# A change to a kernel

A Trainium2 kernel in raw Bass. Each change is traced through the code before it is run; then its result is given, and at the end why.

## The inputs

From the reference program:

~~~python
kernel_name = 'mk_adj_preln_d2_adj_r2_287347'
_drawn_inputs = setup_inputs
def setup_inputs(seed: int=0):
    np.random.seed(seed)
    _w = jnp.asarray
    def _rec_inputs():
        import jax
        import jax.numpy as jnp
        _gk = jax.random.key(seed)
        x = -0.0005207 + 1.001 * jax.random.normal(jax.random.fold_in(_gk, 1), (4096, 128), jnp.float32)
        _w = (1.0 + jnp.arange(4096, dtype=jnp.float32)) ** (-0.5)
        _w = _w / _w.mean()
        _pij = jnp.clip(0.000488281 * _w[:, None] * _w[None, :], 0.0, 1.0)
        _a = jax.random.uniform(jax.random.fold_in(_gk, 2), (4096, 4096)) < _pij
        _af = _a.astype(jnp.float32)
        adj = _af
        return (x, adj)
    x, adj = _rec_inputs()
    def _L0_gnn_setup():
        import jax, jax.numpy as jnp
        import numpy as np
        NEG_INF = -9000000000000000.0
        NEG_SLOPE = 0.2
        key = jax.random.key(seed)
        k1, k2, k3, k4 = jax.random.split(key, 4)
        N, d_in, d_out = (4096, 128, 128)
        x = jax.random.normal(k1, (N, d_in), dtype=jnp.float32)
        adj = jax.random.randint(k2, (N, N), 0, 2).astype(jnp.float32)
        W = jax.random.normal(k3, (d_in, d_out), dtype=jnp.float32) * (1.0 / np.sqrt(d_in))
        a = jax.random.normal(k4, (2 * d_out,), dtype=jnp.float32) * (1.0 / np.sqrt(2 * d_out))
        return {'x': x, 'adj': adj, 'W': W, 'a': a}
    _L0_gnn_all = _L0_gnn_setup()
    _L0_gnn_in = {k: v for k, v in _L0_gnn_all.items() if k in ('W', 'a')}
    del _L0_gnn_all
    def _L1_gnn_setup():
        import jax, jax.numpy as jnp
        import numpy as np
        N = 4096
        D = 128
        CUTOFF = 1.0
        MU = 1.0
        SIGMA = 0.5
        def sensitivity(r, mu, sigma):
            return jnp.exp(-(1.0 / r - 1.0 / mu) ** 2 / (2.0 * sigma * sigma))
        key = jax.random.key(seed)
        k_z, k_d, k_w = jax.random.split(key, 3)
        z = jax.random.normal(k_z, (N, D), dtype=jnp.float32)
        dist_matrix = jax.random.uniform(k_d, (N, N), dtype=jnp.float32) * 2.0 + 0.05
        W = jax.random.normal(k_w, (D, D), dtype=jnp.float32)
        B = jnp.zeros((D,), dtype=jnp.float32)
        return {'z': z, 'dist_matrix': dist_matrix, 'W': W, 'B': B}
    _L1_gnn_all = _L1_gnn_setup()
    _L1_gnn_in = {k: v for k, v in _L1_gnn_all.items() if k in ('W', 'B')}
    del _L1_gnn_all
    return {'x': x, 'adj': adj, 'L0_gnn_W': _L0_gnn_in['W'], 'L0_gnn_a': _L0_gnn_in['a'], 'L1_gnn_W': _L1_gnn_in['W'], 'L1_gnn_B': _L1_gnn_in['B']}
def setup_inputs(seed=0):
    import zlib
    import numpy as np
    out = dict(_drawn_inputs(seed))
    spreads = {'L1_gnn_B': (0.0, 0.1)}
    factors = {}
    for name, (base, spread) in spreads.items():
        noise = np.random.default_rng([zlib.crc32(name.encode()), seed]).standard_normal(out[name].shape)
        drawn = base * np.exp(spread * noise) if base else spread * noise
        out[name] = jnp.asarray(drawn.astype(out[name].dtype))
    for name, factor in factors.items():
        out[name] = (out[name] * factor).astype(out[name].dtype)
    return out
~~~

## The kernel

This version passes the check below. Parts that the changes do not touch are left out, as marked.

~~~python
import concourse.bass as bass
from concourse import mybir
from contextlib import ExitStack
REDUCE_MAX = bass.bass_isa.ReduceOp.max
N, D, P = 4096, 128, 128
NB = N // P
SG = 4
HR = N // SG
KB = HR // P
CC = 4
CW = N // CC
HK = 4
CHUNKS = SG * CC * 2
# ... lines 14 to 16 left out
QA, AA, ONE, WH, SS, DD, TW = 0, 1, 2, 3, 131, 132, 133
# ... lines 18 to 24 left out
TINY = 1.0e-30
EPS = 1e-5
SLOPE = 0.2
RANGE = 20.0
MASKED = -3.0e38
BELOW_ONE = 1.0 - 2.0 ** -24
EDGE = 4096.0
TAKEN = -1.0
SKIPPED = 8192.0
GE = 8
RING_GROUPS = 4
LANES = 16
# ... lines 37 to 43 stand in the diff
    for i in range(1, n):
        at = int((low + (high - low) * i / n) ** 2) // 8 * 8
        if all(abs(at - b) >= 16 for b in bounds):
            bounds.add(at)
    bounds = sorted(bounds)
    return [(lo // BW, lo % BW, lo % BW + hi - lo) for lo, hi in zip(bounds, bounds[1:])]
SEGMENTS = [segments(n) for n in (21, 14, 11, 10)]
def chunk(i):
    s = i // (2 * CC)
    first = 1 if s == 0 else s
    return s, (first + i % (2 * CC) // 2) % CC, i % 2
def is_diagonal(i):
    s, c, _ = chunk(i)
    return s == c
def column_step(s):
    return next(n for n in range(CC * s, CC * s + CC) if chunk(2 * n)[1] == 0)
PIECES = [((0, 1, 2, 3), 32, 16, 32), ((4, 5, 6, 7), 24, 16, 16), ((8, 9, 10, 11), 24, 8, 32),
          ((12, 13, 14), 16, 8, 16), ((15,), 8, 0, 16)]
SUPER_OF_PIECE = [steps[0] // CC for steps, _, _, _ in PIECES]
# ... lines 63 to 76 left out
MAX_LANE = max(LANE_SLOTS)
MAX_SLOTS = max(slots for _, slots, _, _ in PIECES)
MERGE_COL, SHARED_COL = 64, 192
def half_at(t):
    return t % 2 * (KB // 2) + t // 2
def piece_segments(n):
    s = SUPER_OF_PIECE[n]
    columns = {chunk(2 * step)[1] for step in PIECES[n][0]}
    return [x for x in SEGMENTS[s] if x[0] // 2 in columns]
NCAND = max(len(piece_segments(n)) for n in range(len(PIECES))) * 8
DVE_CHECKED = [0, 1, 2, 4, 6, 10, 11, 14, 18, 20, 23, 27]
ACT_CHECKED = [i for i in range(CHUNKS) if i not in DVE_CHECKED]
# ... lines 89 to 94 stand in the diff
DECODE_SHARED_AT = {10: 0, 18: 1, 26: 2}
QUAD_SCORES_AT, PAIR_SCORES_AT = 2, 4
HUB_ORDER = [2, 3, 4, 5, 6, 7, 0, 1]
HUB_AT = {6: [0], 7: [1], 9: [2, 3], 10: [4], 11: [5, 6], 12: [7]}
# ... lines 99 to 108 stand in the diff
EPILOGUE_AT = {20: 0, 28: 1}
OWN_WEIGHTS_AT = {8: 0, 17: 1, 25: 2, CHUNKS: 3}
ADD_OWN_AT = {13: 0, 21: 1, 30: 2}
def gnn_program(nc, x, adj, w0, a0, w1, b1, out):
    fp32, bf16, fp8, i32, u32 = (mybir.dt.float32, mybir.dt.bfloat16, mybir.dt.float8e4, mybir.dt.int32,
                                 mybir.dt.uint32)
    ALU, ACT, AX = mybir.AluOpType, mybir.ActivationFunctionType, mybir.AxisListType
    adj_chunks = adj.rearrange("(s h k p) (c n) -> s c h p k n", s=SG, h=2, k=HK, p=P, n=CW)
    adj_tiles = adj.rearrange("(s p k) n -> s k p n", p=P, k=KB)
    x_octants = x.rearrange("(s p h k) d -> s h p k d", s=SG, p=P, h=2, k=HK)
    out_supers = out.rearrange("(s p k) d -> s p k d", s=SG, p=P, k=KB)
    out_tiles = out.rearrange("(s p k) d -> s k p d", p=P, k=KB)
# ... lines 121 to 123 left out
    with ctx:
        def sb(name, shape, dt=fp32):
            return ctx.enter_context(nc.sbuf_tensor(name, shape, dt))
        def sem(name):
            return ctx.enter_context(nc.semaphore(name))
        ring = sb("adj_ring", [P, AR, HK * CW])
# ... lines 130 to 133 left out
        whe = sb("whe", [P, NB, TW])
# ... lines 135 to 144 left out
        trash_a = sb("trash_a", [P, HK * CW], fp8)
# ... lines 146 to 194 left out
        r_quad = sb("r_quad", [P, 2, KB * 32])
        r_pair = sb("r_pair", [P, 2, HK * 32])
        shared_slots = sb("shared_slots", [32, 32])
        shared_i = sb("shared_i", [P, KB], i32)
        shared_empty = sb("shared_empty", [P, KB], i32)
        shared_lane = sb("shared_lane", [P, KB], i32)
        shared_column = sb("shared_column", [P, KB], i32)
        shared_index = sb("shared_index", [P, 2, KB], i32)
        shared_on = sb("shared_on", [P, 2, KB, KB, HK])
        edge_w = sb("edge_w", [P, GE, KB])
        full = sb("full", [P, len(PIECES), 3])
        bad_v = sb("bad_v", [P, NVC])
# ... lines 207 to 213 stand in the diff
        ends_all = sb("ends_all", [P, 4])
# ... lines 215 to 221 stand in the diff
        top_s = sb("top_s", [P, 1])
        top_l = sb("top_l", [P, 1])
        neg_top = sb("neg_top", [P, 1])
        den = sb("den", [P, 1])
        ring_hi = ring[:, :, :].bitcast(bf16).rearrange("p r (n two) -> p r n two", two=2)[:, :, :, 1]
        bits = bits_i[:, :, :, :].bitcast(fp32)
        w0T = hub_w[:, 0, 0, :]
        s_by_bit = hub_w[:, 1, :, :].rearrange("p b i -> p (b i)")[:, 0:NB * KB]
        hub_rows = hub_w[:, 0, :, :].rearrange("p b i -> p (b i)")[:, 0:E1]
        trash_v = summed[:, :, :].bitcast(fp8).rearrange("p k n -> p (k n)")[:, 0:HK * CW]
        general_mem = spread[:, :, :, :].rearrange("p b e l -> p (b e l)")
        ones, w1_sb, b1_sb, x1_tile, h2, h2T = (general_mem[:, n * D:(n + 1) * D] for n in range(6))
# ... lines 234 to 250 left out
        def diagonal_of(i):
            slot = ring[:, i % AR, :]
            return bass.AP(slot.tensor, slot.offset + i % 2 * HK * P, [list(slot.ap[0]), [CW + P, HK], [1, P]])
        bank = [ctx.enter_context(nc.psum_tensor(f"bank{n}", [P, 512], fp32)) for n in range(8)]
# ... lines 255 to 260 left out
        w_loaded, a_loaded, hub_whe_loaded = sem("w_loaded"), sem("a_loaded"), sem("hub_whe_loaded")
        x_loaded = [sem(f"x_loaded{o}") for o in range(XO)]
        adj_ready = [sem(f"adj_ready{c}") for c in range(AR)]
        small_set, ident_set, mask_step, masks_set, code_set, tail_set = (
            sem(n) for n in ("small_set", "ident_set", "mask_step", "masks_set", "code_set", "tail_set"))
        w0T_done, w0T_copied, wa_done, wa_copied = (
            sem(n) for n in ("w0T_done", "w0T_copied", "wa_done", "wa_copied"))
        stats_set, moments_set, std_set, rstd_set, shift_set, hn_done, hT_done, hT_copied = (
            sem(n) for n in ("stats_set", "moments_set", "std_set", "rstd_set", "shift_set", "hn_done", "hT_done", "hT_copied"))
        whe_done, whe_copied = sem("whe_done"), sem("whe_copied")
        ends_step, ends_reduced, dmax_set, end_max_set, a_set, qa_set, sd_set, pair_done, self_set = (
            sem(n) for n in ("ends_step", "ends_reduced", "dmax_set", "end_max_set", "a_set", "qa_set", "sd_set",
                             "pair_done", "self_set"))
        s_by_bit_set, s_slots_done, r_slots_set, r_rows_done, r_rows_set = (
            sem(n) for n in ("s_by_bit_set", "s_slots_done", "r_slots_set", "r_rows_done", "r_rows_set"))
        checked_v, signed, checked_a, diag_cleared, diag_clean, packed, scanned = (
            sem(n) for n in ("checked_v", "signed", "checked_a", "diag_cleared", "diag_clean", "packed", "scanned"))
        hub_turned, hub_kept, r_hub_set, hub_scaled, hub_w_set, hub_added, hub_rows_set, hub_spread = (
            sem(n) for n in ("hub_turned", "hub_kept", "r_hub_set", "hub_scaled", "hub_w_set", "hub_added", "hub_rows_set",
                             "hub_spread"))
        col_turned, col_scaled, hub_square_clear, col_w_set, col_added = (
            sem(n) for n in ("col_turned", "col_scaled", "hub_square_clear", "col_w_set", "col_added"))
        picked, removed, full_seen, placed_set, words_done, decode_step, index_set, bits_set, table_stored = (
            sem(n) for n in ("picked", "removed", "full_seen", "placed_set", "words_done", "decode_step", "index_set", "bits_set",
                             "table_stored"))
        gathered = [sem(f"gathered{g}") for g in range(RING_GROUPS)]
        last_gathered = [sem(f"last_gathered{e}") for e in range(LAST_TURNS)]
        part_weighed, part_masked = sem("part_weighed"), sem("part_masked")
        weight_step, spread_set, scattered, acc_read, epilogue_step, stored = (
            sem(n) for n in ("weight_step", "spread_set", "scattered", "acc_read", "epilogue_step",
                             "stored"))
        part_spread, part_scattered, part_inverse, part_finished, own_w_set, own_added = (
            sem(n) for n in ("part_spread", "part_scattered", "part_inverse", "part_finished", "own_w_set", "own_added"))
        shared_set, s_by_quad_set, quads_done, r_quad_set, merged, shared_cand_set, shared_picked, shared_removed = (
            sem(n) for n in ("shared_set", "s_by_quad_set", "quads_done", "r_quad_set", "merged", "shared_cand_set",
                             "shared_picked", "shared_removed"))
# ... lines 297 to 303 stand in the diff
            sem(n) for n in ("g0_vec", "g0_exp", "g0_tr", "g0_ev", "g0_mm", "g0_std", "g0_h2tr",
                             "g0_h2T", "g0_msg"))
        g1_loaded, g1_vec, g1_act, g1_tr, g1_ev, g1_mm, g1_row_free = (
            sem(n) for n in ("g1_loaded", "g1_vec", "g1_act", "g1_tr", "g1_ev", "g1_mm", "g1_row_free"))
        def gathered_upto(g):
            return 16 * sum(ROWS_OF_GROUP[m] for m in range(g % RING_GROUPS, g + 1, RING_GROUPS))
        block = ctx.enter_context(nc.Block())
        @block.sync
        def _(sp):
            def load_chunk(i):
                s, c, h = chunk(i)
                sp.dma_start(ring[:, i % AR, :].rearrange("p (k n) -> p k n", k=HK),
# ... lines 316 to 323 left out
            for i in range(AR, CHUNKS):
# ... lines 325 to 330 left out
                if old in DVE_CHECKED:
                    sp.wait_ge(checked_v, DVE_CHECKED.index(old) + 1)
                else:
                    sp.wait_ge(checked_a, ACT_CHECKED.index(old) + 1)
# ... lines 335 to 341 left out
            sp.wait_ge(flag_set, 1)
            general = sp.value_load(flag[0:1, 0:1])
# ... lines 344 to 376 left out
        def _(pool):
# ... lines 378 to 381 left out
            nc.gpsimd.tensor_scalar(offdiag[:, :], ident[:, :], -1.0, 1.0, ALU.mult, ALU.add).then_inc(code_set, 1)
# ... lines 383 to 398 left out
            for b in range(N // BW):
                nc.gpsimd.memset(code_w[64:128, b, :], float(BW * b // 64)).then_inc(code_set, 1)
# ... lines 401 to 405 left out
            nc.gpsimd.memset(whe[:, :, ONE], 1.0).then_inc(tail_set, 1)
# ... lines 407 to 413 left out
            for s in range(SG):
                pool.dma_start(table_supers[s], whe[:, s * KB:(s + 1) * KB, :]).then_inc(table_stored, 16)
            pool.wait_ge(table_stored, 16 * SG)
            pool.dma_start(hub_whe[:, :], table[0:P, :]).then_inc(hub_whe_loaded, 16)
            for g in range(GROUPS):
                n = PIECE_OF_GROUP[g]
                if IS_SHARED[g]:
                    pool.wait_ge(shared_index_set, n + 1)
                elif g == FIRST_GROUP[n]:
                    pool.wait_ge(index_set, n + 1)
                if g < RING_GROUPS:
                    pool.wait_ge(whe_done, 2 * XO)
                else:
                    pool.wait_ge(scattered, g - RING_GROUPS + 1)
                for t in range(ROWS_OF_GROUP[g]):
                    at = (g - FIRST_GROUP[n]) * GE + t
                    row_of = shared_index[:, n % 2, t:t + 1] if IS_SHARED[g] else index[:, n % 3, at:at + 1]
                    pool.indirect_dma_start(
                        out=rows[:, g % RING_GROUPS * GE + t, :], out_offset=None, in_=table,
# ... lines 433 to 438 stand in the diff
            pe.wait_ge(w_loaded, 16)
            nc.tensor.transpose(bank[7][:, 0:D], w0_sb[:, 0:D], ident[:, :]).then_inc(w0T_done, 1)
            pe.wait_ge(w0T_copied, 1)
            pe.wait_ge(a_loaded, 16)
            nc.tensor.matmul(bank[6][:, 0:2], w0T, a_sb[:, :], start=True, stop=True).then_inc(wa_done, 1)
            def transpose_h(n):
                pe.wait_ge(hn_done, n + 1)
                if n >= 2:
                    pe.wait_ge(hT_copied, n - 1)
                for b in range(4):
                    last = nc.tensor.transpose(bank[4 + n % 2][:, b * P:(b + 1) * P],
                                               hn_block(4 * n + b), ident[:, :])
# ... lines 451 to 461 left out
            def turn_hub(i):
# ... lines 463 to 466 left out
                columns = ring_hi[:, i % AR, 0:CW].rearrange("p (m b) -> p b m", b=KB)
# ... lines 468 to 472 left out
            def turn_columns(i):
# ... lines 474 to 485 left out
                for k in range(HK):
                    if s + h + k:
                        last = nc.tensor.matmul(to[:, k * P:(k + 1) * P], ring_hi[:, i % AR, k * CW:k * CW + P],
                                                ident_bf[:, :], start=True, stop=True, skip_group_check=True)
                last.then_inc(col_turned, 1)
            def pack(i):
# ... lines 492 to 498 left out
                if i in CLEANED:
                    pe.wait_ge(diag_clean, CLEANED.index(i) + 1)
                ks = [k for k in range(h * HK, (h + 1) * HK) if s or k]
                for half in range(2):
# ... lines 503 to 508 left out
                    for k in ks:
                        row_at = k % HK * CW + half * BW
                        own = k * P - half * BW
                        if i in CLEANED and 0 <= own < BW:
# ... lines 513 to 528 left out
            def row_scores(s, half):
# ... lines 530 to 542 left out
                for b in range(4):
                    nb = KB * s + 4 * half + b
                    last = nc.tensor.transpose(to[:, b * P:(b + 1) * P], whe[:, nb, SS:SS + 1].broadcast_to([P, P]),
                                               ident[:, :])
                last.then_inc(r_rows_done, 1)
            def hub_group(m):
# ... lines 549 to 551 left out
                for b in range(4):
                    last = nc.tensor.matmul(bank[7][:, 0:E1], hub_w[:, m % 2, b, :],
                                            whe[:, 4 * HUB_ORDER[m] + b, ONE:ONE + E1],
                                            start=(m + b == 0), stop=(m + b == XO + 2))
                last.then_inc(hub_added, 1)
            def place(n):
                to = bank[4] if n == 0 else bank[7]
                if n == 0:
                    pe.wait_ge(hub_kept, 2 * CC)
                elif n == 2:
                    pe.wait_ge(r_rows_set, 2 * SG)
                elif n == 4:
                    pe.wait_ge(shared_on_set, n)
                else:
                    pe.wait_ge(col_w_set, 2 * SUPER_OF_PIECE[n] + 2)
                pe.wait_ge(picked, sum(ROUNDS[:n + 1]))
                pe.wait_ge(shared_set, 7)
                for q in range(HK):
                    at = MERGE_COL + q * REST[n]
                    last = nc.tensor.matmul(to[0:32, at:at + REST[n]], own_lane[:, q, :],
                                            slots[:, LANE_SLOTS[n]:LANE_SLOTS[n] + REST[n]],
                                            start=True, stop=True, skip_group_check=True)
                last.then_inc(merged, 1)
                if LANE_GROUPS[n]:
                    pe.wait_ge(placed_set, n + 1)
                    for g in range(LANE_GROUPS[n]):
                        last = nc.tensor.matmul(to[:, g * GE:(g + 1) * GE], placed[:, g, :], turn_of_p[:, :],
                                                start=True, stop=True, skip_group_check=True)
                    last.then_inc(words_done, 1)
# ... lines 581 to 596 left out
            def add_columns(s):
# ... lines 598 to 607 left out
                for t in range(KB):
                    last = nc.tensor.matmul(acc_of(t), weights[:, t, :], hub_whe[:, ONE:ONE + E1], start=(t % 3 == 0),
                                            stop=True, skip_group_check=True)
                last.then_inc(col_added, 1)
            def add_own(s):
                pe.wait_ge(own_w_set, s + 1)
                for t in range(KB):
                    last = nc.tensor.matmul(acc_of(t), own_w[:, t, :], whe[:, s * KB + t, ONE:ONE + E1], start=False,
                                            stop=True, skip_group_check=True)
                last.then_inc(own_added, 1)
            def scatter_turn(g, t):
                whole = ROWS_OF_GROUP[g] == GE
                turn = t if whole else t // 2
                at = t if whole else half_at(t)
                return nc.tensor.matmul(acc_of(t), spread[:, g % 2, at * KB:(at + 1) * KB, :],
                                        rows[:, g % RING_GROUPS * GE + turn, ONE:ONE + E1], start=False, stop=True,
                                        skip_group_check=True)
            def scatter(g):
                pe.wait_ge(gathered[g % RING_GROUPS], gathered_upto(g))
                pe.wait_ge(spread_set, g + 1)
                for t in range(KB):
                    last = scatter_turn(g, t)
# ... lines 630 to 637 stand in the diff
                pe.wait_ge(part_spread, e + 1)
                for t in (2 * e, 2 * e + 1):
                    last = scatter_turn(GROUPS - 1, t)
                last.then_inc(part_scattered, 1)
            def spread_hub():
                pe.wait_ge(hub_rows_set, 1)
                where = ident[:, :].rearrange("p (m t) -> p t m", t=KB)
                for t in range(KB):
                    last = nc.tensor.matmul(acc_of(t)[0:P // KB, :], where[:, t, :], hub_rows, start=False,
                                            stop=True, skip_group_check=True)
                last.then_inc(hub_spread, 1)
            transpose_h(0)
# ... lines 650 to 659 left out
            for i in range(CHUNKS):
# ... lines 661 to 671 left out
                if i in PLACE_AT:
                    place(PLACE_AT[i])
                for m in HUB_AT.get(i - 1, ()):
                    hub_group(m)
                if i == SPREAD_HUB_AT:
                    spread_hub()
                if i in ADD_COLUMNS_AT:
                    add_columns(ADD_COLUMNS_AT[i])
                if i == PLACE_LATE_AT:
                    place(3)
                if i in ADD_OWN_AT:
                    add_own(ADD_OWN_AT[i])
                if i in SCATTER_AT:
                    scatter(SCATTER_AT[i])
                if i in PLACE_SHARED_AT:
# ... lines 687 to 692 stand in the diff
            add_columns(SG - 1)
            add_own(SG - 1)
            scatter(8)
            scatter(9)
            scatter_last(0)
            scatter_last(1)
            scatter_last(2)
            scatter_last(3)
            count_bad()
            def general_transposes(tr, ev, t):
                for n in range(8):
                    if n >= 4:
# ... lines 705 to 710 left out
            pe.wait_ge(flag_set, 1)
            general = pe.value_load(flag[0:1, 0:1])
            with pe.If(general != 0):
# ... lines 714 to 721 left out
                with pe.Fori(0, NB) as t:
# ... lines 723 to 725 left out
                    for jb in range(NB):
                        last = nc.tensor.matmul(bank[4][:, 0:D], g_wT[:, jb * P:(jb + 1) * P], whe[:, jb, WH:WH + D],
# ... lines 728 to 744 left out
        def _(act):
# ... lines 746 to 767 left out
            def copy_projection(n):
                for half in range(2):
                    act.wait_ge(whe_done, 2 * n + half + 1)
                    nb = 4 * n + 2 * half
                    nc.scalar.activation(whe[:, nb:nb + 2, WH:TW],
                                         bank[6 + half][:, 0:2 * (D + 2)].rearrange("p (b n) -> p b n", b=2),
                                         ACT.Copy).then_inc(whe_copied, 1)
            def keep_hub(i):
                c = chunk(i)[1]
                for half in range(2):
                    act.wait_ge(hub_turned, i + half + 1)
                    nc.scalar.activation(hub_mask[:, KB * c + 4 * half:KB * c + 4 * half + 4, :],
                                         bank[4 + half][:, :].rearrange("p (b i) -> p b i", b=4),
                                         ACT.Copy, saturate=False).then_inc(hub_kept, 1)
            def check(i):
                n = ACT_CHECKED.index(i)
                act.wait_ge(adj_ready[i % AR], (i // AR + 1) * 16)
                if n >= 1:
                    act.wait_ge(checked_a, n)
# ... lines 787 to 792 stand in the diff
                act.wait_ge(r_rows_done, 2 * s + half + 1)
                if s:
                    act.wait_ge(col_scaled, s)
                    act.wait_ge(r_hub_set, 1)
                source = bank[4 + half] if s == 0 else bank[5 + half] if s == 1 else bank[7]
                nc.scalar.activation(r_rows[:, 4 * half:4 * half + 4, :],
                                     source[:, :].rearrange("p (b i) -> p b i", b=4), ACT.Exp,
                                     scale=-(1 - SLOPE)).then_inc(r_rows_set, 1)
            def own_weights(s):
                act.wait_ge(self_set, 1)
                if s:
                    act.wait_ge(own_added, s)
# ... lines 805 to 821 left out
            row_weights(0, 0)
            row_weights(0, 1)
            act.wait_ge(dmax_set, 1)
            nc.scalar.activation(whe[:, :, AA], whe[:, :, DD], ACT.Exp, bias=neg_dmax[:, :]).then_inc(a_set, 1)
            nc.scalar.activation(whe[:, :, QA], whe[:, :, DD], ACT.Exp, scale=SLOPE, bias=neg_dmax[:, :]).then_inc(qa_set, 1)
# ... lines 827 to 831 left out
            for i in range(CHUNKS):
                for s, half in ROW_WEIGHTS_AT.get(i, ()):
                    row_weights(s, half)
# ... lines 835 to 852 left out
                if i in ACT_CHECKED:
                    check(i)
# ... lines 855 to 861 left out
            act.wait_ge(flag_set, 1)
            general = act.value_load(flag[0:1, 0:1])
# ... lines 864 to 885 left out
        def _(dve):
            def mask(ins, n):
                ins.then_inc(mask_step, 1)
                dve.wait_ge(mask_step, n)
            mask(nc.vector.memset(iota[:, 0:1], 0.0), 1)
            for n in range(7):
                w = 1 << n
                mask(nc.vector.tensor_scalar(iota[:, w:2 * w], iota[:, 0:w], float(w), None, ALU.add), 2 + n)
# ... lines 894 to 897 left out
            mask(nc.vector.tensor_tensor(part_of[:, :], part_mod[:, 0:1], quarter_of[:, :], ALU.add), 14)
            nc.vector.tensor_scalar(ident[:, :], iota[:, :], part_of[:, :], None, ALU.is_equal).then_inc(ident_set, 1)
            dve.wait_ge(ident_set, 1)
            nc.vector.tensor_reduce(lane_of_p[:, :], ident[:, :].rearrange("p (l j) -> p l j", j=KB), AX.X,
                                    ALU.add).then_inc(mask_step, 1)
            nc.vector.tensor_reduce(turn_of_p[:, :], ident[:, :].rearrange("p (l j) -> p j l", j=KB), AX.X,
                                    ALU.add).then_inc(mask_step, 1)
            nc.vector.tensor_reduce(bit_of_m[:, :], ident[:, :].rearrange("p (k l) -> p k l", k=KB), AX.X,
                                    ALU.add).then_inc(mask_step, 1)
            nc.vector.tensor_reduce(lane_of_m[:, :], ident[:, :].rearrange("p (k l) -> p l k", k=KB), AX.X,
                                    ALU.add).then_inc(mask_step, 1)
# ... lines 909 to 929 left out
            def check(i):
                n = DVE_CHECKED.index(i)
                dve.wait_ge(adj_ready[i % AR], (i // AR + 1) * 16)
                if n:
                    dve.wait_ge(checked_v, n)
                nc.vector.scalar_tensor_tensor(trash_v, ring[:, i % AR, :], 1.0, ring[:, i % AR, :],
                                               ALU.is_ge, ALU.not_equal,
                                               accum_out=bad_v[:, n:n + 1], saturate=False).then_inc(checked_v, 1)
            def clear_diagonal(i):
                dve.wait_ge(checked_v, DVE_CHECKED.index(i) + 1)
# ... lines 940 to 943 left out
            def clean_diagonal(i):
                dve.wait_ge(adj_ready[i % AR], (i // AR + 1) * 16)
                dve.wait_ge(code_set, 1)
                if i >= 8:
                    dve.wait_ge(packed, i - 7 if i % 2 == 0 else i - 7)
                nc.vector.tensor_tensor(clean[:, i % 2, :, :], diagonal_of(i),
                                        offdiag[:, :].rearrange("p (o n) -> p o n", o=1).broadcast_to([P, HK, P]),
                                        ALU.mult).then_inc(diag_clean, 1)
# ... lines 952 to 963 left out
            def pick(n):
# ... lines 965 to 973 left out
                nc.vector.tensor_reduce(full[:, n, 0:1], cand[:, 0:w].rearrange("p (g e) -> p g e", e=8)[:, :, 7],
                                        AX.X, ALU.max)
# ... lines 976 to 994 left out
            def pick_shared(n):
# ... lines 996 to 1002 left out
                nc.vector.tensor_tensor(shared_cand[:, 0:w].rearrange("p (q r) -> p q r", q=HK),
                                        source[0:32, MERGE_COL:MERGE_COL + w].rearrange("p (q r) -> p q r", q=HK),
                                        iota[0:32, 0:HK].rearrange("p (q o) -> p q o", o=1).broadcast_to([32, HK, REST[n]]),
                                        ALU.add).then_inc(shared_cand_set, 1)
# ... lines 1007 to 1027 left out
            def decode_shared(n):
                w = TURNS[n]
                source = (bank[4] if n == 0 else bank[7])[:, SHARED_COL:SHARED_COL + w]
                def step(ins):
                    ins.then_inc(shared_step, 1)
# ... lines 1033 to 1037 left out
                step(nc.vector.tensor_scalar(shared_empty[:, 0:w], source, HK * EDGE, SKIPPED, ALU.is_lt, ALU.mult))
# ... lines 1039 to 1053 left out
                step(nc.vector.tensor_tensor(
                    lane_is[:, 0:w, :], shared_lane[:, 0:w].rearrange("p (e o) -> p e o", o=1).broadcast_to([P, w, HK]),
                    lane_number[:, :].rearrange("p (o q) -> p o q", o=1).broadcast_to([P, w, HK]), ALU.is_equal))
# ... lines 1057 to 1064 left out
            def decode(n):
# ... lines 1066 to 1072 left out
                nc.vector.tensor_scalar(empty_i[:, 0:w], source[:, 0:w], EDGE, SKIPPED, ALU.is_lt,
# ... lines 1074 to 1166 left out
            def hub(m):
# ... lines 1168 to 1172 left out
                dve.wait_ge(hub_kept, 2 * (next(i for i in range(0, 2 * CC, 2) if chunk(i)[1] == n // 2) // 2) + n % 2 + 1)
                if m >= 2:
                    dve.wait_ge(hub_added, m - 1)
                for b in range(4):
                    nb = 4 * n + b
                    last = nc.vector.tensor_scalar(hub_w[:, m % 2, b, :], r_hub[:, :], whe[:, nb, QA:QA + 1],
                                                   whe[:, nb, AA:AA + 1], ALU.mult, ALU.max)
# ... lines 1180 to 1206 left out
            def epilogue(s):
# ... lines 1208 to 1215 left out
                for n, (lo, hi) in enumerate(LAST_PARTS):
                    dve.wait_ge(epilogue_step, 3 * s + n + 1)
                    for t in range(lo, hi):
                        own = x_sb[:, s * KB + t, :]
                        last = nc.vector.scalar_tensor_tensor(own, acc_of(t)[:, 1:E1], rden[:, t:t + 1], own, ALU.mult,
                                                              ALU.add)
                last.then_inc(acc_read, 1)
            def finish_last(n):
# ... lines 1224 to 1230 left out
                for t in range(lo, hi):
                    own = x_sb[:, (SG - 1) * KB + t, :]
                    last = nc.vector.scalar_tensor_tensor(own, acc_of(t)[:, 1:E1], rden[:, t:t + 1], own, ALU.mult, ALU.add)
                last.then_inc(part_finished, 1)
            def judge_early():
                def verdict(ins, n):
                    ins.then_inc(verdict_step, 1)
                    dve.wait_ge(verdict_step, n)
                dve.wait_ge(checked_v, NVC)
                dve.wait_ge(full_seen, len(PIECES))
                dve.wait_ge(shared_seen, len(PIECES))
                dve.wait_ge(end_max_set, 1)
                nc.vector.tensor_reduce(verdicts[:, 1:2], bad_v[:, :], AX.X, ALU.max).then_inc(verdict_step, 1)
                verdict(nc.vector.tensor_reduce(verdicts[:, 2:3], full[:, :, :].rearrange("p s n -> p (s n)"), AX.X, ALU.max), 2)
                verdict(nc.vector.tensor_scalar(verdicts[:, 1:2], verdicts[:, 1:2], 0.0, None, ALU.is_le), 3)
                verdict(nc.vector.tensor_scalar(verdicts[:, 2:3], verdicts[:, 2:3], EDGE, verdicts[:, 1:2],
# ... lines 1247 to 1265 stand in the diff
            moments(1)
            dve.wait_ge(wa_done, 1)
            nc.vector.tensor_copy(w0_sb[:, D:D + 2], bank[6][:, 0:2]).then_inc(wa_copied, 1)
            moments(2)
            for o in range(XO):
                deviation_inverse(o)
                if o + MOMENTS_AHEAD < XO:
                    moments(o + MOMENTS_AHEAD)
            for i in range(2):
                check(i)
            nc.vector.tensor_reduce(kq_of_m[:, :, :], ident[:, :].rearrange("p (k q c) -> p k c q", k=KB, q=HK), AX.X,
                                    ALU.add).then_inc(shared_set, 1)
            nc.vector.tensor_reduce(quad_of_m[:, :], lane_of_m[:, :].rearrange("p (q c) -> p q c", q=HK), AX.X,
                                    ALU.add).then_inc(mask_step, 1)
            nc.vector.tensor_reduce(quad_of_e[:, :], ident[:, :].rearrange("p (q j) -> p q j", q=HK), AX.X,
                                    ALU.add).then_inc(shared_set, 1)
            nc.vector.tensor_reduce(hq_of_e[:, :], ident[:, :].rearrange("p (x j) -> p x j", x=2 * HK), AX.X,
                                    ALU.add).then_inc(mask_step, 1)
            nc.vector.tensor_reduce(quad_of_tq[:, :], ident[0:32, 0:32].rearrange("p (t q) -> p q t", q=HK), AX.X,
                                    ALU.add).then_inc(mask_step, 1)
            nc.vector.tensor_reduce(turn_of_tq[:, :], ident[0:32, 0:32].rearrange("p (t q) -> p t q", q=HK), AX.X,
                                    ALU.add).then_inc(shared_set, 1)
            nc.vector.tensor_reduce(pair_of_tq[:, :], ident[0:32, 0:32].rearrange("p (u x) -> p x u", u=HK), AX.X,
                                    ALU.add).then_inc(mask_step, 1)
            nc.vector.tensor_reduce(half_of_tq[:, :], ident[0:32, 0:32].rearrange("p (u x) -> p u x", u=HK), AX.X,
                                    ALU.add).then_inc(shared_set, 1)
            nc.vector.tensor_scalar(own_lane[:, :, :].rearrange("p c (t q) -> p c t q", t=KB),
                                    ident[:, :].rearrange("p (q c t) -> p c t q", q=HK, c=HK), float(HK), None,
# ... lines 1294 to 1304 left out
            for n, (col, op, neg) in enumerate(((DD, ALU.max, False), (DD, ALU.min, True),
                                                (SS, ALU.max, False), (SS, ALU.min, True))):
                nc.vector.tensor_reduce(ends[:, n:n + 1], whe[:, :, col], AX.X, op, negate=neg).then_inc(ends_step, 1)
            nc.vector.tensor_tensor(sd_sum[:, :], whe[:, :, SS], whe[:, :, DD], ALU.add).then_inc(sd_set, 1)
            nc.vector.tensor_tensor(s_by_bit.rearrange("p (n k) -> p n k", k=KB),
                                    whe[:, :, SS:SS + 1].broadcast_to([P, NB, KB]),
                                    bit_of_m[:, :].rearrange("p (o k) -> p o k", o=1).broadcast_to([P, NB, KB]),
                                    ALU.mult).then_inc(s_by_bit_set, 1)
            dve.wait_ge(shared_set, 7)
            nc.vector.tensor_tensor(s_by_quad.rearrange("p (n x) -> p n x", x=32),
                                    whe[:, :, SS:SS + 1].broadcast_to([P, NB, 32]),
                                    kq_of_m[:, :, :].rearrange("p (o k) c -> p o (k c)", o=1).broadcast_to([P, NB, 32]),
                                    ALU.mult).then_inc(s_by_quad_set, 1)
            dve.wait_ge(ends_reduced, 1)
# ... lines 1319 to 1327 stand in the diff
                if i == 5:
                    dve.wait_ge(pair_done, 1)
                    dve.wait_ge(a_set, 1)
                    nc.vector.scalar_tensor_tensor(w_self[:, :], pair_ii[:, :], 1.0, whe[:, :, AA], ALU.max,
                                                   ALU.mult).then_inc(self_set, 1)
                    dve.wait_ge(r_rows_set, 2)
                    dve.wait_ge(s_slots_done, 1)
                    nc.vector.tensor_copy(r_hub[:, :].rearrange("p (l t) -> p l t", t=KB),
                                          r_rows[:, :, 0:LANES].rearrange("p t l -> p l t")).then_inc(r_hub_set, 1)
                    dve.wait_ge(self_set, 1)
                if i in DECODE_AT:
                    decode(DECODE_AT[i])
                    pick_shared(DECODE_AT[i])
                if i in DECODE_SHARED_AT:
                    decode_shared(DECODE_SHARED_AT[i])
                if chunk(i - 1)[1] == 0:
                    column(i - 1)
                if i in SCAN_AT:
# ... lines 1346 to 1351 stand in the diff
                    weigh(WEIGH_AT[i])
                if i in EPILOGUE_AT:
                    epilogue(EPILOGUE_AT[i])
            decode_shared(3)
# ... lines 1356 to 1364 stand in the diff
            weigh_last(1)
# ... lines 1366 to 1372 stand in the diff
            dve.wait_ge(flag_set, 1)
            general = dve.value_load(flag[0:1, 0:1])
            with dve.If(general != 0):
                nc.vector.memset(ones, 1.0).then_inc(g_ones, 1)
                for n in range(8):
                    if n >= 1:
                        dve.wait_ge(g_drow, n)
                    nc.vector.tensor_tensor(g_diag_d.rearrange("p (k i) -> p k i", k=GB),
                                            ident[:, :].rearrange("p (o i) -> p o i", o=1).broadcast_to([P, GB, P]),
                                            whe[:, GB * n:GB * (n + 1), DD:DD + 1].broadcast_to([P, GB, P]),
                                            ALU.mult).then_inc(g_diag, 1)
                dve.wait_ge(g_drow_set, 8)
                dve.wait_ge(g_b1, 16)
                dve.wait_ge(g_x, 16 * XO)
                with dve.Fori(0, NB) as t:
                    def step(ins, n):
                        ins.then_inc(g0_vec, 1)
# ... lines 1390 to 1396 left out
                    step(nc.vector.tensor_tensor(g_score, g_score, row, ALU.add), 3)
                    step(nc.vector.tensor_scalar(s_tile[:, :], whe[:, bass.ds(t, 1), SS], 1.0, None, ALU.mult), 4)
                    step(nc.vector.tensor_reduce(top[:, :], g_score, AX.X, ALU.max), 5)
                    step(nc.vector.tensor_scalar(g_score, g_score, s_tile[:, :], None, ALU.add), 6)
                    step(nc.vector.scalar_tensor_tensor(g_score, g_score, SLOPE, g_score, ALU.mult, ALU.max), 7)
                    step(nc.vector.tensor_tensor(top_s[:, :], top[:, :], s_tile[:, :], ALU.add), 8)
# ... lines 1403 to 1408 left out
                    step(nc.vector.scalar_tensor_tensor(x1_tile, bank[4][:, 0:D], rden[:, 0:1],
                                                        x_sb[:, bass.ds(t, 1), :], ALU.mult, ALU.add), 12)
# ... lines 1411 to 1418 left out
                    step(nc.vector.tensor_tensor(msg[:, bass.ds(t, 1), :], bank[6][:, 0:D], b1_sb, ALU.add), 18)
                with dve.Fori(0, NB) as t:
                    def step(ins, n):
                        ins.then_inc(g1_vec, 1)
                        dve.wait_ge(g1_vec, G1_STEPS * t + n)
                    dve.wait_ge(g1_loaded, t * 16 + 16)
                    step(nc.vector.tensor_scalar(g_wT, g_adj, 0.0, TINY, ALU.is_equal, ALU.mult), 1)
                    step(nc.vector.tensor_tensor(g_weight, g_adj, g_wT, ALU.add), 2)
# ... lines 1427 to 1431 left out
                    for c in range(SG):
                        columns = slice(c * HR, (c + 1) * HR)
                        last = nc.vector.scalar_tensor_tensor(
                            g_weight[:, columns].rearrange("p (k q) -> p k q", k=KB),
                            g_adj[:, columns].rearrange("p (q k) -> p k q", k=KB), 1.0,
                            g_score[:, columns].rearrange("p (k q) -> p k q", k=KB), ALU.is_lt, ALU.mult)
# ... lines 1438 to 1440 left out
                    step(nc.vector.tensor_tensor(g_out, bank[4][:, 0:D], x_sb[:, bass.ds(t, 1), :],
                                                 ALU.add), 6)
# ... lines 1443 to 1456 left out
~~~

## The check

Each version is built for the chip and then run in the instruction-level simulator with its race detector on. The run must end, and the outputs must be finite and agree with the reference within bounds. A version can fail by a data race, a semaphore race, a deadlock, NaN or inf, wrong values, a read of memory that it has not written, or a refusal by the build. The simulator fills memory that was never written with NaN and refuses most reads of bytes that still belong to an earlier tile. The race detector takes semaphore waits and drains, with what follows from them, as order. Queue order serves between TensorE's matmuls and transposes, except in the row-tile case below; on another engine it does not order a compute instruction's write after an earlier compute instruction's read, whatever the distance. It also counts as data races, when nothing orders them, two engines on one PSUM bank and 32-partition quadrant, reads included; two matmuls from different row tiles of one tiling mode into one bank and quadrant; and two Pool instructions in which different Q7 cores both read or both write the same 16 partitions, the cores being counted from each operand's start partition. A wait on an engine's compute instruction covers its earlier compute instructions. Most reads of SBUF or PSUM bytes last written under another tensor's name are refused, padding included.

## Change 1, to the kernel above

~~~diff
--- before.py
+++ after.py
@@ -37,7 +37,7 @@
 STEPS = SG * CC
 LAST_PARTS = [(0, 3), (3, 6), (6, KB)]
 STORES = SG - 1 + len(LAST_PARTS)
-VERDICTS = 9
+VERDICTS = 6
 def segments(n):
     bounds = {P} | {BW * b for b in range(1, N // BW + 1)}
     low, high = P ** 0.5, N ** 0.5
@@ -89,6 +89,7 @@
 CLEARED = 6
 CLEANED = [i for i in range(CHUNKS) if is_diagonal(i) and i != CLEARED]
 NVC, NAC = len(DVE_CHECKED), len(ACT_CHECKED)
+CHECK_AT = {26 if i == 23 else i: i for i in DVE_CHECKED}
 SCAN_AT = {2 * n + 2: n for n in range(STEPS - 1)}
 PICK_AT = {8: 0, 16: 1, 24: 2, 30: 3}
 DECODE_AT = {9: 0, 17: 1, 25: 2, 31: 3}
@@ -99,10 +100,12 @@
 HUB_ROWS_AT = 14
 SPREAD_HUB_AT = 16
 ROW_SCORES_AT = {9: [(1, 0), (1, 1)], 18: [(2, 0)], 19: [(2, 1)], 22: [(3, 0)], 23: [(3, 1)]}
-ROW_WEIGHTS_AT = {10: [(1, 0), (1, 1)], 19: [(2, 0)], 20: [(2, 1)], 23: [(3, 0)], 24: [(3, 1)]}
-WEIGH_AT = {13: 0, 15: 1, 18: 2, 21: 3, 24: 4, 25: 5, 28: 6, 31: 7}
-SCATTER_AT = {14: 0, 16: 1, 19: 2, 22: 3, 24: 4, 26: 5, 31: 6}
-PLACE_AT = {8: 0, 16: 1, 24: 2}
+ROW_WEIGHTS_AT = {10: [(1, 0), (1, 1)], 19: [(2, 0)], 20: [(2, 1)], 23: [(3, 1)]}
+ROW_WEIGHTS_AMID = {22: (3, 0)}
+WEIGH_AT = {13: 0, 17: 1, 18: 2, 21: 3, 25: 4, 26: 5, 28: 6, 31: 7}
+SCATTER_AT = {14: 0, 17: 1, 19: 2, 22: 3, 25: 4, 26: 5, 31: 6}
+PLACE_AT = {8: 0}
+PLACE_BEHIND = {15: 1, 23: 2}
 PLACE_SHARED_AT = {9: 0, 17: 1, 25: 2, 30: 3}
 PLACE_LATE_AT = 29
 ADD_COLUMNS_AT = {13: 0, 21: 1, 29: 2}
@@ -207,7 +210,6 @@
         signs = sb("signs", [P, NAC])
         sizes = sb("sizes", [P, NAC])
         excess = sb("excess", [P, NAC])
-        plain = sb("plain", [P, NAC])
         verdicts = sb("verdicts", [P, 3])
         rden = sb("rden", [P, KB])
         ends = sb("ends", [P, 4])
@@ -215,7 +217,7 @@
         neg_dmax = sb("neg_dmax", [P, 1])
         end_max = sb("end_max", [P, 1])
         good = sb("good", [P, 1])
-        bad = sb("bad", [P, 1])
+        bad = sb("bad", [P, NAC + 1])
         flag = sb("flag", [P, 1], i32)
         s_tile = sb("s_tile", [P, 1])
         top = sb("top", [P, 1])
@@ -297,7 +299,8 @@
         shared_placed_set, shared_seen, shared_done, shared_step, shared_index_set, shared_on_set = (
             sem(n) for n in ("shared_placed_set", "shared_seen", "shared_done", "shared_step", "shared_index_set",
                              "shared_on_set"))
-        verdict_step, bad_reduced, flag_set = sem("verdict_step"), sem("bad_reduced"), sem("flag_set")
+        verdict_step, scalar_judged, bad_reduced, flag_set = (
+            sem(n) for n in ("verdict_step", "scalar_judged", "bad_reduced", "flag_set"))
         g_x, g_w1, g_b1, g_ones, g_loaded, g_diag, g_drow, g_drow_set = (
             sem(n) for n in ("g_x", "g_w1", "g_b1", "g_ones", "g_loaded", "g_diag", "g_drow", "g_drow_set"))
         g0_vec, g0_exp, g0_tr, g0_ev, g0_mm, g0_std, g0_h2tr, g0_h2T, g0_msg = (
@@ -433,6 +436,13 @@
                         in_offset=bass.IndirectOffsetOnAxis(ap=row_of.bitcast(u32), axis=0),
                         bounds_check=N - 1, oob_is_err=False).then_inc(
                             last_gathered[t] if g == GROUPS - 1 else gathered[g % RING_GROUPS], 16)
+            pool.wait_ge(checked_a, NAC)
+            nc.gpsimd.tensor_scalar(excess[:, :], sizes[:, :], 2.0, None, ALU.mult).then_inc(scalar_judged, 1)
+            pool.wait_ge(scalar_judged, 1)
+            nc.gpsimd.tensor_tensor(excess[:, :], excess[:, :], signs[:, :], ALU.add).then_inc(scalar_judged, 1)
+            pool.wait_ge(scalar_judged, 2)
+            nc.gpsimd.tensor_scalar(bad[:, 0:NAC], excess[:, :], float(HK * CW), 0.5, ALU.is_equal,
+                                    ALU.is_lt).then_inc(scalar_judged, 1)
         @block.tensor
         def _(pe):
             pe.wait_ge(ident_set, 1)
@@ -630,8 +640,9 @@
                 last.then_inc(scattered, 1)
             def count_bad():
                 pe.wait_ge(verdict_step, VERDICTS)
+                pe.wait_ge(scalar_judged, 3)
                 pe.wait_ge(shared_on_set, len(PIECES))
-                nc.tensor.matmul(bank[7][0:1, 0:1], whe[:, 0, ONE:ONE + 1], bad[:, :], start=True,
+                nc.tensor.matmul(bank[7][0:1, 0:NAC + 1], whe[:, 0, ONE:ONE + 1], bad[:, :], start=True,
                                  stop=True).then_inc(bad_reduced, 1)
             def scatter_last(e):
                 pe.wait_ge(last_gathered[e], 16)
@@ -687,6 +698,8 @@
                     place_shared(PLACE_SHARED_AT[i])
                 for s, half in ROW_SCORES_AT.get(i, ()):
                     row_scores(s, half)
+                if i in PLACE_BEHIND:
+                    place(PLACE_BEHIND[i])
             place(4)
             scatter(7)
             place_shared(4)
@@ -787,6 +800,8 @@
                 nc.scalar.activation(trash_a[:, :], ring[:, i % AR, :], ACT.Sign, bias=below_one[:, :], scale=-1.0,
                                      accum_out=signs[:, n:n + 1], saturate=False).then_inc(signed, 1)
                 act.wait_ge(signed, n + 1)
+                if i in ROW_WEIGHTS_AMID:
+                    row_weights(*ROW_WEIGHTS_AMID[i])
                 nc.scalar.activation(trash_a[:, :], ring[:, i % AR, :], ACT.Abs,
                                      accum_out=sizes[:, n:n + 1], saturate=False).then_inc(checked_a, 1)
             def row_weights(s, half):
@@ -1247,19 +1262,10 @@
                                                 ALU.is_lt, ALU.mult), 4)
                 verdict(nc.vector.tensor_scalar(good[:, :], end_max[:, :], RANGE, verdicts[:, 2:3],
                                                 ALU.is_le, ALU.mult), 5)
-            def judge_scalar_checks():
-                def verdict(ins, n):
-                    ins.then_inc(verdict_step, 1)
-                    dve.wait_ge(verdict_step, n)
-                dve.wait_ge(checked_a, NAC)
-                verdict(nc.vector.scalar_tensor_tensor(excess[:, :], sizes[:, :], 2.0, signs[:, :],
-                                                       ALU.mult, ALU.add), 6)
-                verdict(nc.vector.tensor_scalar(plain[:, :], excess[:, :], float(HK * CW), None, ALU.is_equal), 7)
-                verdict(nc.vector.tensor_reduce(verdicts[:, 0:1], plain[:, :], AX.X, ALU.min), 8)
-                verdict(nc.vector.tensor_scalar(bad[:, :], verdicts[:, 0:1], good[:, :], 0.5, ALU.mult, ALU.is_lt), 9)
+                verdict(nc.vector.tensor_scalar(bad[:, NAC:NAC + 1], good[:, :], 0.5, None, ALU.is_lt), 6)
             def set_flag():
                 dve.wait_ge(bad_reduced, 1)
-                nc.vector.tensor_copy(flag[0:1, :], bank[7][0:1, 0:1]).then_inc(flag_set, 1)
+                nc.vector.tensor_reduce(flag[0:1, :], bank[7][0:1, 0:NAC + 1], AX.X, ALU.max).then_inc(flag_set, 1)
             moments(0)
             dve.wait_ge(w0T_done, 1)
             nc.vector.tensor_copy(w0T, bank[7][:, 0:D]).then_inc(w0T_copied, 1)
@@ -1319,9 +1325,9 @@
             nc.vector.tensor_scalar(neg_dmax[:, :], ends_all[:, 0:1], -1.0, None, ALU.mult).then_inc(dmax_set, 1)
             nc.vector.tensor_reduce(end_max[:, :], ends_all[:, :], AX.X, ALU.max).then_inc(end_max_set, 1)
             for i in range(2, CHUNKS):
-                if i in CLEANED:
+                if i in CLEANED and i < 2 * CC + 2:
                     clean_diagonal(i)
-                if i in DVE_CHECKED:
+                if i in CHECK_AT and CHECK_AT[i] == i:
                     check(i)
                 if i == CLEARED:
                     clear_diagonal(i)
@@ -1346,6 +1352,10 @@
                     scan(SCAN_AT[i])
                 if i in PICK_AT:
                     pick(PICK_AT[i])
+                if i in CLEANED and i >= 2 * CC + 2:
+                    clean_diagonal(i)
+                if i in CHECK_AT and CHECK_AT[i] < i:
+                    check(CHECK_AT[i])
                 for m in HUB_AT.get(i, ()):
                     hub(m)
                 if i in WEIGH_AT:
@@ -1356,9 +1366,9 @@
             scan(STEPS - 1)
             pick(4)
             pick_shared(4)
+            judge_early()
             epilogue(2)
             decode_shared(4)
-            judge_early()
             weigh(8)
             weigh(9)
             weigh_last(0)
@@ -1366,7 +1376,6 @@
             weigh_last(2)
             weigh_last(3)
             finish_last(0)
-            judge_scalar_checks()
             finish_last(1)
             finish_last(2)
             set_flag()
~~~

### Trace

1. Hunks in order.
- `VERDICTS` 9→6: the `verdict_step` count PE awaits.
- `CHECK_AT` moves DVE check of chunk 23 to iteration 26 (`ring`, `bad_v`, `trash_v`, `checked_v`).
- `ROW_WEIGHTS_AT`/`ROW_WEIGHTS_AMID`: ACT's (3,0) goes inside check(22), (3,1) to 23 (`r_rows`, bank 7).
- `WEIGH_AT`/`SCATTER_AT`: groups 1, 4 and 5 shift. `PLACE_BEHIND`: place(1) and place(2) go to the ends of PE iterations 15 and 23 (bank 7, `merged`, `words_done`).
- `plain` removed, `bad` [P,21]; new semaphore `scalar_judged`.
- Pool gets three ops on `excess`, `sizes`, `signs`, `bad`. `count_bad` widens to 21 columns of bank 7.
- PE calls `place` behind `row_scores`; ACT calls `row_weights` amid check.
- `judge_early` gains verdict 6, `judge_scalar_checks` goes, and `set_flag` reduces 21 columns.
- DVE runs clean_diagonal for i≥10 and check(23) after scan and pick; `judge_early` precedes `epilogue(2)`.

2. Check counts. `DVE_CHECKED` has 12 entries, so NVC=12 and NAC=20. Keys of `CHECK_AT` are 0,1,2,4,6,10,11,14,18,20,26,27; 26 was not a key, so none collides. Chunk 23 has n=10, waits `checked_v`≥10 and makes it 11; chunk 27 waits 11 and makes 12. Sync frees chunk 23's slot at `DVE_CHECKED.index(old) + 1` = 11, so the late read still precedes reuse.

3. Can the late check stall the loads? AR is left out. Chunk 23+AR cannot load until check(23). Before it, DVE iteration 26 needs decode_shared(2), fed by PE's `place_shared(2)` at 25, and scan(12), which concerns step 12, chunks 24 and 25. With AR of 3 the blocked chunk would be 26, not needed yet. Only a two-slot ring would stall here, and nothing printed suggests one.

4. `trash_v` lies over `summed`. Could check(23), now directly behind scan(12), overwrite bytes that scan(12) reads with no order? The check writes 4096 bytes per partition. In the unchanged schedule scan(0) is at 2, iteration 3 has no check, column or pick, and check(4) waits, beside its own chunk's load, only for `checked_v`≥3, which check(2) gave before scan(0). The same scan-then-check adjacency, with the same non-covering wait, therefore already stands. What scan does inside is not printed, so this stays a small residue. Behind check(23) come weigh(5) and, at 27, check(27); the latter has its own wait.

5. Diagonals. `chunk` gives diagonals 6,7,8,9,16,17,24,25, so CLEANED is 7,8,9,16,17,24,25. The first three remain early; the other four keep their order, so `CLEANED.index(i)+1` still matches: 16→4, 24→6. `clean` slot 0 at 16 waits `packed`≥9, at 24 ≥17; slot 1 at 17 ≥10. These waits are unchanged.

6. Is there a cycle around place(1)? PE at the end of 15 waits `picked` from pick(1), at DVE 16, and `col_w_set`≥4. Chunks 14 and 15 have c=0, so column(15) runs at DVE 16 before scan(7) and pick(1). Both need PE's turn and pack of chunk 15. Their calls are in lines left out at the head of the PE loop; column at i-1 on DVE matches a turn at i on PE. DVE 16 no longer needs to clean 16 first, and PE packs 16 after place(1). DVE 15 has lost weigh(1), and scatter(1) moved to 17. This order closes, given those loop-head calls serve chunk i.

7. Bank 7 for place(1). Hub groups end at PE 13 and `HUB_ROWS_AT` is 14 on ACT. PE waits for `hub_rows_set` in `turn_columns(14)`, ahead of place(1), so the hub rows read is ordered. Between place(1) and decode(1) at DVE 17, PE has spread_hub on the accumulators and scatter(1); no row scores until 18. Nothing visible overwrites the words.

8. place(2), end of PE 23. It waits `r_rows_set`≥8 and pick(2) at DVE 24. ACT gives (2,1) at 20 as the sixth, (3,0) amid check(22) as the seventh, (3,1) at 23 as the eighth. PE issues row_scores (3,0) at 22 and (3,1) at 23, before `PLACE_BEHIND`. pick(2) follows scan(11), chunks 22 and 23, needing neither cleaned 24 nor DVE's check(23). No cycle. Both bank-7 readings by ACT are complete before place(2) writes.

9. ACT inside check(22). 22 is not in `DVE_CHECKED`, so ACT checks it and the insert runs. It waits `r_rows_done`≥7, `col_scaled`≥3 and `r_hub_set`. Super 2's c=0 chunks are 20 and 21; column(20) runs at DVE 21 before weigh. DVE 21 and PE 22 need nothing that ACT does after check(22) in the printed lines. Holding slot 22 only delays a later load. `trash_a` is untouched by the Exp, and the `r_rows` reuse has its guard. `row_weights` is defined before the loop calls check.

10. Weigh and scatter pairs: 1 at 17/17, 4 at 25/25, 5 at 26/26. Place_shared(1) at PE 17 is behind scatter(1), which needs weigh(1) late in DVE 17; DVE 17's decode and pick_shared need place(1), already at 15. DVE asks for shared turn 1 only at 18. At 25, weigh(4) is served by earlier scatters, scatter(4) follows it, then place_shared(2), read at DVE 26. Epilogue(0) at 20 and add_columns(1) at 21 still separate groups 2 and 3. Group order and semaphore counts are unchanged.

11. Pool tail. `pool.wait_ge(checked_a, NAC)` is 20, and each Abs increment follows the Sign on ACT, so `sizes` and `signs` are written. The three ops raise `scalar_judged` 1,2,3, with waits 1 and 2 between dependent ones. Every operand is SBUF fp32 from partition 0, so the Trainium skill's GPSIMD ban on PSUM (PSUM page) does not bite. Values: for zeros z and ones o, signs = z-o and sizes = o, so the sum is z+o = 4096; `is_equal` gives 1 and `is_lt` 0.5 gives 0. Good.

12. Does the Pool tail sit behind something count_bad blocks? The last gather, g=GROUPS-1=10 (scatter 0–9 plus the last), waits `scattered`≥7, scatter(6) at PE 31. `count_bad` comes after `scatter_last(3)`. No cycle.

13. judge_early. Waits are `checked_v` 12, `full_seen` 5, `shared_seen` 5 and `end_max_set` 1, now before decode_shared(4). Would `shared_seen` be raised in decode_shared, giving a hang? Its increment line is left out. The semaphores are named in flow order: shared_picked, shared_removed, shared_placed_set, shared_seen, then shared_done and shared_step, the latter decode_shared's own. That fits pick_shared, issued just before. Not proved, but favoured. Verdict 6 reads `good` after the wait for 5 and writes column 20; PE's wait of 6 matches.

14. count_bad. `bad` columns 0–19 come from Pool (`scalar_judged`≥3), 20 from DVE (`verdict_step`≥6); both are awaited. The matmul is [P,1] by [P,21] fp32, 84 bytes of bank 7 with start=True. The old verdict wait came after later DVE work; is bank 7 still free? `shared_on_set`≥5 follows decode_shared(4)'s read of `source`, and pick_shared(4) is earlier. `epilogue` reaches accumulators by `acc_of`, which add_columns uses, while place(4) uses bank 7, and `weigh` works on SBUF. Closed.

15. set_flag. DVE waits `bad_reduced` and reduces 21 written PSUM columns on one partition, one PSUM input, into i32 SBUF. Could the builder call this low-precision accumulation? The operation is max over exact small counts into a 4-byte type, nothing is summed. Zero yields flag 0, positive yields nonzero. Removed `plain` and `verdicts[:,0:1]` have no printed reader.

16. Weighing. No printed line gives a fault. The riskiest new access is `count_bad` reading `bad` from two writers, closed by `pe.wait_ge(scalar_judged, 3)` with the verdict wait. Residual risks are where `shared_seen` rises (hang), `summed` near check(23) (race), and the integer output of the max. The forecast is a pass.

Verdict before the run: it passes the check (chance of passing: 80 in 100).

### Result

The version passed the check.

## Why change 1 passed

A near version deadlocked:

~~~text
DeadlockException: Deadlock detected!
simulate(): machine quiescent with 51 timeline(s) still parked — deadlock:
  core 0 I-1020: parked on SemWait { wait: SyncWait { sync_type: semaphore, id: 155, ant_name: Some("diag_clean"), wait_mode: sem_ge_imm, wait_value: Some(1), wait_reg: None }, receive_overhead_ns: 29 }
  core 0 I-1038: parked on Devic
~~~

From that version to this one:

~~~diff
--- before.py
+++ after.py
@@ -1326,4 +1326,6 @@
             nc.vector.tensor_reduce(end_max[:, :], ends_all[:, :], AX.X, ALU.max).then_inc(end_max_set, 1)
             for i in range(2, CHUNKS):
+                if i in CLEANED and i < 2 * CC + 2:
+                    clean_diagonal(i)
                 if i in CHECK_AT and CHECK_AT[i] == i:
                     check(i)
~~~

The fragile place is the split of DVE's diagonal cleaning. `CLEANED` is 7, 8, 9, 16, 17, 24, 25. The later call takes only `i >= 2 * CC + 2`, that is from 10, so chunks 7, 8 and 9 depend on `if i in CLEANED and i < 2 * CC + 2:` at the head of the loop. PE's pack asks for `pe.wait_ge(diag_clean, CLEANED.index(i) + 1)`, which is 1 for chunk 7.

The near version lacks just that early call, and its message shows an instruction parked on `diag_clean` with wait value 1. Likely this is PE at chunk 7. There DVE's first cleaning would be that of chunk 16, and before its multiply it waits for `packed` of at least 16 - 7 = 9. If `packed` rises once per chunk, as that wait implies, PE stopped at chunk 7 never brings it there, and each engine waits for the other. DVE likely parks sooner, since its `decode(0)` at iteration 9 reads what PE's `place(0)` writes at iteration 8; either way it never reaches a cleaning. The rule is the code's own semaphore counting.

In this version the two conditions split `CLEANED` with no gap or overlap. The increments keep their order, so counts 1 to 3 arrive early and 4 to 7 later, as PE expects. The simulator pass is evidence only for the simulated run; the chip was not run.

The trace in hindsight. Step 5 decided it: three diagonals stay early, four move, and indexes and `packed` waits match. It did not ask what PE does if an early one is missing, though it set down the needed numbers.

Step 1 is false in part: "groups 1, 4 and 5 shift" holds for `WEIGH_AT`, but `SCATTER_AT` keeps `26: 5`, so only groups 1 and 4 shift there.

Steps 3, 4, 6 and 13 rested on left-out lines: the value of AR, scan's inner steps, the loop-head calls, and where `shared_seen` rises, which was guessed from name order. The pass settles that the simulator found no hang from `shared_seen`, no race at check(23), and no refusal of the integer max. It does not show where `shared_seen` is raised.

To carry over. When a producer's calls are split between two places in a loop by index, check that the conditions cover every index once, and that each count arrives before the producer needs work of the consumer that lies behind the consumer's wait for that count.
